# A change to a kernel

A Trainium2 kernel in Tile. Each change is traced through the code before it is run; then its result is given, and at the end why.

## The reference

~~~python
import numpy as np
import jax
import jax.numpy as jnp
def _softmax(x, axis=-1):
    return jax.nn.softmax(x, axis=axis)
def _gelu(x):
    return jax.nn.gelu(x, approximate=True)
def _silu(x):
    return jax.nn.silu(x)
def _sigmoid(x):
    return jax.nn.sigmoid(x)
def _layernorm(x, axis=-1, eps=1e-5):
    m = jnp.mean(x, axis=axis, keepdims=True)
    v = jnp.var(x, axis=axis, keepdims=True)
    return (x - m) / jnp.sqrt(v + eps)
def _scatter_add(tgt, idx, src, axis=0):
    return tgt.at[idx].add(src)
def _segment_sum(src, seg, n):
    return jax.ops.segment_sum(src, seg, n)
kernel_name = 'mk_conv_preact_d2_conv_nchw256_d268d0'
def setup_inputs(seed: int = 0):
    np.random.seed(seed)
    _w = jnp.asarray
    def _rec_inputs():
        import jax
        import jax.numpy as jnp
        _gk = jax.random.key(seed)
        x = 7.22e-05 + 1 * jax.random.normal(jax.random.fold_in(_gk, 1), (32, 256, 32, 32), jnp.float32)
        return x
    x = _rec_inputs()
    def _L0_conv_setup():
        import jax, jax.numpy as jnp
        import numpy as np
        EXP_BITS = 5
        MAN_BITS = 10
        STRIDE = 1
        PAD = 1
        def float_quantize(x, exp_bits=EXP_BITS, man=MAN_BITS):
            emax = 2 ** (exp_bits - 1) - 1
            emin = 1 - emax
            ax = jnp.abs(x)
            e = jnp.floor(jnp.log2(jnp.where(ax > 0, ax, 1.0)))
            e = jnp.clip(e, emin, emax)
            scale = jnp.exp2(e - man)
            q = jnp.round(x / scale) * scale
            maxval = (2.0 - 2.0 ** (-man)) * 2.0 ** emax
            q = jnp.clip(q, -maxval, maxval)
            return jnp.where(ax > 0, q, jnp.zeros_like(x))
        def quant_gemm(a, b):
            return float_quantize(float_quantize(a) @ float_quantize(b))
        def _unfold(x, kh, kw):
            p = jax.lax.conv_general_dilated_patches(x, (kh, kw), (STRIDE, STRIDE), [(PAD, PAD), (PAD, PAD)])
            B, CK, Ho, Wo = p.shape
            a = p.reshape(B, CK, Ho * Wo).transpose(0, 2, 1)
            return (a, Ho, Wo)
        key = jax.random.key(seed)
        k1, k2, k3 = jax.random.split(key, 3)
        B, C, H, W = (32, 256, 32, 32)
        O, K = (256, 3)
        fan_in = C * K * K
        bound = 1.0 / np.sqrt(fan_in)
        x = jax.random.normal(k1, (B, C, H, W), dtype=jnp.float32)
        weight = jax.random.uniform(k2, (O, C, K, K), dtype=jnp.float32, minval=-bound, maxval=bound)
        bias = jax.random.uniform(k3, (O,), dtype=jnp.float32, minval=-bound, maxval=bound)
        return {'x': x, 'weight': weight, 'bias': bias}
    _L0_conv_all = _L0_conv_setup()
    _L0_conv_in = {k: v for k, v in _L0_conv_all.items() if k in ('weight', 'bias', )}
    del _L0_conv_all
    def _L1_conv_setup():
        import jax, jax.numpy as jnp
        import numpy as np
        K = 7
        PAD = 3
        G = 16
        GC = 16
        BN_EPS = 1e-05
        key = jax.random.key(seed)
        ks = jax.random.split(key, 6)
        C = 256
        Cr = C // 4
        O2 = K * K * G
        x = jax.random.normal(ks[0], (4, C, 56, 56), dtype=jnp.float32)
        w1 = jax.random.normal(ks[1], (Cr, C), dtype=jnp.float32) * (1.0 / np.sqrt(C))
        bn_gamma = jnp.ones((Cr,), dtype=jnp.float32)
        bn_beta = jnp.zeros((Cr,), dtype=jnp.float32)
        bn_mean = jax.random.normal(ks[2], (Cr,), dtype=jnp.float32) * 0.1
        bn_var = jax.random.uniform(ks[3], (Cr,), dtype=jnp.float32, minval=0.5, maxval=1.5)
        w2 = jax.random.normal(ks[4], (O2, Cr), dtype=jnp.float32) * (1.0 / np.sqrt(Cr))
        b2 = jnp.zeros((O2,), dtype=jnp.float32)
        return {'x': x, 'w1': w1, 'bn_gamma': bn_gamma, 'bn_beta': bn_beta, 'bn_mean': bn_mean, 'bn_var': bn_var, 'w2': w2, 'b2': b2}
    _L1_conv_all = _L1_conv_setup()
    _L1_conv_in = {k: v for k, v in _L1_conv_all.items() if k in ('w1', 'bn_gamma', 'bn_beta', 'bn_mean', 'bn_var', 'w2', 'b2', )}
    del _L1_conv_all
    return {
        "x": x,
        "L0_conv_weight": _L0_conv_in["weight"],
        "L0_conv_bias": _L0_conv_in["bias"],
        "L1_conv_w1": _L1_conv_in["w1"],
        "L1_conv_bn_gamma": _L1_conv_in["bn_gamma"],
        "L1_conv_bn_beta": _L1_conv_in["bn_beta"],
        "L1_conv_bn_mean": _L1_conv_in["bn_mean"],
        "L1_conv_bn_var": _L1_conv_in["bn_var"],
        "L1_conv_w2": _L1_conv_in["w2"],
        "L1_conv_b2": _L1_conv_in["b2"],
    }
def reference(x, L0_conv_weight, L0_conv_bias, L1_conv_w1, L1_conv_bn_gamma, L1_conv_bn_beta, L1_conv_bn_mean, L1_conv_bn_var, L1_conv_w2, L1_conv_b2):
    import jax
    import jax.numpy as jnp
    def _L0_conv_ref(x, weight, bias):
        import jax, jax.numpy as jnp
        import numpy as np
        EXP_BITS = 5
        MAN_BITS = 10
        STRIDE = 1
        PAD = 1
        def float_quantize(x, exp_bits=EXP_BITS, man=MAN_BITS):
            emax = 2 ** (exp_bits - 1) - 1
            emin = 1 - emax
            ax = jnp.abs(x)
            e = jnp.floor(jnp.log2(jnp.where(ax > 0, ax, 1.0)))
            e = jnp.clip(e, emin, emax)
            scale = jnp.exp2(e - man)
            q = jnp.round(x / scale) * scale
            maxval = (2.0 - 2.0 ** (-man)) * 2.0 ** emax
            q = jnp.clip(q, -maxval, maxval)
            return jnp.where(ax > 0, q, jnp.zeros_like(x))
        def quant_gemm(a, b):
            return float_quantize(float_quantize(a) @ float_quantize(b))
        def _unfold(x, kh, kw):
            p = jax.lax.conv_general_dilated_patches(x, (kh, kw), (STRIDE, STRIDE), [(PAD, PAD), (PAD, PAD)])
            B, CK, Ho, Wo = p.shape
            a = p.reshape(B, CK, Ho * Wo).transpose(0, 2, 1)
            return (a, Ho, Wo)
        B = x.shape[0]
        O, C, kh, kw = weight.shape
        a, Ho, Wo = _unfold(x, kh, kw)
        a2 = a.reshape(B * Ho * Wo, C * kh * kw)
        w2 = weight.reshape(O, -1)
        out = quant_gemm(a2, w2.T) + bias[None, :]
        out = out.reshape(B, Ho * Wo, O).transpose(0, 2, 1)
        return out.reshape(B, O, Ho, Wo)
    def _L1_conv_ref(x, w1, bn_gamma, bn_beta, bn_mean, bn_var, w2, b2):
        import jax, jax.numpy as jnp
        import numpy as np
        K = 7
        PAD = 3
        G = 16
        GC = 16
        BN_EPS = 1e-05
        b, C, H, W = x.shape
        y = jnp.einsum('oc,bchw->bohw', w1, x)
        scale = bn_gamma * jax.lax.rsqrt(bn_var + BN_EPS)
        y = jax.nn.relu(y * scale[None, :, None, None] + (bn_beta - bn_mean * scale)[None, :, None, None])
        w = jnp.einsum('oc,bchw->bohw', w2, y) + b2[None, :, None, None]
        w = w.reshape(b, G, K * K, H, W)
        xp = jnp.pad(x, ((0, 0), (0, 0), (PAD, PAD), (PAD, PAD)))
        patches = jnp.stack([xp[:, :, i:i + H, j:j + W] for i in range(K) for j in range(K)], axis=2)
        patches = patches.reshape(b, G, GC, K * K, H, W)
        out = jnp.einsum('bgkhw,bgckhw->bgchw', w, patches)
        return out.reshape(b, C, H, W)
    def _gn(v, G=32, eps=1e-5):
        B_, C_, H_, W_ = v.shape
        g = v.reshape(B_, G, C_ // G, H_, W_)
        m = jnp.mean(g, axis=(2, 3, 4), keepdims=True)
        s = jnp.var(g, axis=(2, 3, 4), keepdims=True)
        return ((g - m) / jnp.sqrt(s + eps)).reshape(v.shape)
    def _ln_c(v, eps=1e-6):
        m = jnp.mean(v, axis=1, keepdims=True)
        s = jnp.var(v, axis=1, keepdims=True)
        return (v - m) / jnp.sqrt(s + eps)
    def _ln_t(v, eps=1e-5):
        m = jnp.mean(v, axis=-1, keepdims=True)
        s = jnp.var(v, axis=-1, keepdims=True)
        return (v - m) / jnp.sqrt(s + eps)
    def _to_tokens(v):
        B_, C_, H_, W_ = v.shape
        return v.reshape(B_, C_, H_ * W_).transpose(0, 2, 1)
    def _from_tokens(t, like):
        B_, C_, H_, W_ = like.shape
        return t.transpose(0, 2, 1).reshape(B_, C_, H_, W_)
    x = x + _L0_conv_ref(_gn(x), L0_conv_weight, L0_conv_bias)
    x = x + _L1_conv_ref(_gn(x), L1_conv_w1, L1_conv_bn_gamma, L1_conv_bn_beta, L1_conv_bn_mean, L1_conv_bn_var, L1_conv_w2, L1_conv_b2)
    return x
~~~

## The kernel

This version passes the check below.

~~~python
from contextlib import ExitStack
import concourse.bass as bass
import concourse.tile as tile
from concourse import mybir
from concourse.masks import make_identity
from concourse._compat import with_exitstack
F16 = mybir.dt.float16
F32 = mybir.dt.float32
AF = mybir.ActivationFunctionType
ALU = mybir.AluOpType
P = 128
B, C, H, W = 32, 256, 32, 32
N = H * W
NT = 512
RT = NT // W
CH = C // P
K0, PAD0 = 3, 1
K1, PAD1 = 7, 3
TAPS = K1 * K1
CR = 64
G = 16
GC = C // G
GN = 8
SQ = 32
GN_EPS = 1e-5
BN_EPS = 1e-5
F16_MAX = 65504.0
XR = 4
RG = 2
KP = P // RG
TR = RG * XR
SIDES = 2
JC = W // SIDES
K = H // TR
M = K * SIDES
WIN = XR + K1 - 1
WINC = JC + K1 - 1
WINI = JC + PAD1
WB = G * WIN
WPIX = K1 * WB + XR
SW = K1 * G
S = H + 2 * PAD1
T = 4
TW = P // T
PAIR = 3 * GC
PAIRS = G // 2
ROW = S * WPIX
WR = 4
NBAND = 3
SHARE = 4
NPIX = 6
RING = 24
FRONT = -56
LOAD = -63
LEAD = 18
@with_exitstack
def tile_quant_conv_then_involution(
    ctx: ExitStack,
    tc: tile.TileContext,
    x: bass.AP,
    w0: bass.AP,
    bias0: bass.AP,
    w1: bass.AP,
    bn_gamma: bass.AP,
    bn_beta: bass.AP,
    bn_mean: bass.AP,
    bn_var: bass.AP,
    w2: bass.AP,
    b2: bass.AP,
    out: bass.AP,
):
    nc = tc.nc
    PSUM = bass.MemoryType.PSUM
    const = ctx.enter_context(tc.tile_pool(name="const", bufs=1))
    xpool = ctx.enter_context(tc.tile_pool(name="xpool", bufs=5))
    small = ctx.enter_context(tc.tile_pool(name="small", bufs=2))
    work = ctx.enter_context(tc.tile_pool(name="work", bufs=2))
    dram = ctx.enter_context(tc.tile_pool(name="dram", bufs=1, space=bass.MemoryType.DRAM))
    ps_w = ctx.enter_context(tc.tile_pool(name="ps_w", bufs=1, space=PSUM))
    ps_acc = ctx.enter_context(tc.tile_pool(name="ps_acc", bufs=1, space=PSUM))
    ps_c = ctx.enter_context(tc.tile_pool(name="ps_c", bufs=1, space=PSUM))
    ps_m = ctx.enter_context(tc.tile_pool(name="ps_m", bufs=1, space=PSUM))
    def load_x(b):
        xt = xpool.tile([P, CH, N], F32, tag="x", name=f"x_{b}")
        for h in range(CH):
            nc.sync.dma_start(xt[:, h], x[b, h * P : (h + 1) * P])
        return xt
    def rsqrt(v, shape, tag):
        s = small.tile(shape, F32, tag=f"{tag}_s", name=f"{tag}_s")
        nc.scalar.activation(s, v, AF.Sqrt)
        r = small.tile(shape, F32, tag=f"{tag}_r", name=f"{tag}_r")
        nc.vector.reciprocal(r, s)
        t = small.tile(shape, F32, tag=f"{tag}_t", name=f"{tag}_t")
        nc.vector.tensor_mul(t, r, r)
        nc.vector.tensor_mul(t, t, v)
        nc.vector.tensor_scalar(t, t, -0.5, 1.5, ALU.mult, ALU.add)
        o = small.tile(shape, F32, tag=f"{tag}_o", name=f"{tag}_o")
        nc.vector.tensor_mul(o, r, t)
        return o
    x_tiles = {0: load_x(0)}
    ident = const.tile([P, P], F32, name="ident")
    make_identity(nc, ident)
    xq = const.tile([P, CH, H, W], F16, name="xq")
    eps = const.tile([P, 1], F32, name="eps")
    nc.gpsimd.memset(eps, GN_EPS)
    three_halves = const.tile([P, 1], F32, name="three_halves")
    nc.gpsimd.memset(three_halves, 1.5)
    sums_sb = [[[const.tile([P, SQ], F32, name=f"sums_{i}{l}{v}") for v in range(2)] for l in range(2)] for i in range(2)]
    for t in sum(sum(sums_sb, []), []):
        nc.gpsimd.memset(t, 0.0)
    y_sb = [const.tile([P, N // 2], F32, name=f"y_{i}") for i in range(2)]
    bands = [const.tile([P, SIDES, WINC * WB + XR], F32, name=f"band_{i}") for i in range(NBAND)]
    for t in bands[CH:]:
        nc.gpsimd.memset(t, 0.0)
    pixels = [const.tile([P, 2, PAIRS, PAIR], F32, name=f"pixels_{i}") for i in range(NPIX)]
    for t in pixels:
        nc.gpsimd.memset(t, 0.0)
    w_sb = const.tile([P, 2, RING, G, WIN], F32, name="w_sb")
    nc.vector.memset(w_sb, 0.0)
    wd = dram.tile([H, S, WPIX], F32, name="wd")
    acc = [ps_acc.tile([P, RG, NT], F32, name=f"acc_{d}") for d in range(SIDES)]
    wq = const.tile([P, CH, K0 * K0, C], F16, name="wq")
    for kh in range(CH):
        wf = bands[kh].rearrange("p d n -> p (d n)")[:, : K0 * K0 * C].rearrange("p (k c) -> p k c", c=C)
        nc.sync.dma_start(wf, w0[kh * P : (kh + 1) * P])
        nc.vector.tensor_scalar(wq[:, kh], wf, F16_MAX, -F16_MAX, ALU.min, ALU.max)
        nc.gpsimd.memset(bands[kh], 0.0)
    w2_sb = const.tile([P, K1, SW], F32, name="w2_sb")
    for i in range(2):
        nc.sync.dma_start(w2_sb[i * CR : (i + 1) * CR], w2)
    b2_sb = const.tile([P, 2, SW], F32, name="b2_sb")
    for dj in range(K1):
        t, e = divmod(dj, 2)
        nc.sync.dma_start(b2_sb[t * TW : (t + 1) * TW, e], b2[dj].partition_broadcast(TW))
    bias_sb = const.tile([P, CH], F32, name="bias_sb")
    nc.sync.dma_start(bias_sb, bias0.rearrange("(h p) -> p h", p=P))
    w1_sb = const.tile([P, CH, CR], F32, name="w1_sb")
    nc.sync.dma_start(w1_sb, w1.rearrange("(h p) o -> p h o", p=P))
    bn = const.tile([P, 4], F32, name="bn")
    for i, v in enumerate((bn_gamma, bn_beta, bn_mean, bn_var)):
        for r in range(2):
            nc.sync.dma_start(bn[r * CR : (r + 1) * CR, i : i + 1], v.unsqueeze(1))
    bn_ve = const.tile([P, 1], F32, name="bn_ve")
    nc.vector.tensor_scalar(bn_ve, bn[:, 3:4], BN_EPS, None, ALU.add)
    bn_r = rsqrt(bn_ve, [P, 1], "bn")
    bn_scale = const.tile([P, 1], F32, name="bn_scale")
    nc.vector.tensor_mul(bn_scale, bn[:, 0:1], bn_r)
    bn_shift = const.tile([P, 1], F32, name="bn_shift")
    nc.vector.tensor_mul(bn_shift, bn[:, 2:3], bn_scale)
    nc.vector.tensor_sub(bn_shift, bn[:, 1:2], bn_shift)
    for col, cols, at, n in (
        (0, S, K1 * WB, XR),
        (PAD1, PAD1, 0, PAD1 * WB),
        (W, PAD1, (K1 - PAD1) * WB, PAD1 * WB),
    ):
        to = bass.AP(
            tensor=wd.tensor,
            offset=wd.offset + col * WPIX + at,
            ap=[[ROW, H], [WPIX, cols], [1, n]],
        )
        nc.sync.dma_start(to, bands[NBAND - 1][:H, 0, :n].unsqueeze(1).to_broadcast([H, cols, n]))
    class GroupNorm:
        def __init__(self, b, layer):
            self.tiles = list(sums_sb[b % 2][layer])
        def begin(self, parts):
            self.parts = parts
            self.sums = self.tiles.pop(0)
        def add_up(self, src, part, h, n0, n1, func, bias=0.0):
            junk = work.tile([P, N], F16, tag="junk", name="junk", bufs=1)
            i = part * CH + h
            nc.scalar.activation(
                junk[:, n0:n1], src[:, h, n0:n1], func, bias=bias, accum_out=self.sums[:, i : i + 1]
            )
        def group(self):
            if self.parts == 2:
                nc.vector.tensor_add(self.sums[:, :CH], self.sums[:, :CH], self.sums[:, CH : 2 * CH])
            across = small.tile([P, SQ], F32, tag="across", name="across")
            nc.vector.transpose(across, self.sums)
            total = small.tile([P, SQ // GN], F32, tag="total", name="total")
            nc.vector.tensor_reduce(
                total, across.rearrange("p (g r) -> p g r", r=GN), mybir.AxisListType.X, ALU.add
            )
            back = small.tile([P, SQ], F32, tag="back", name="back")
            nc.vector.transpose(back, total.unsqueeze(2).to_broadcast([P, SQ // GN, GN]))
            return back[:, :CH]
        def means(self):
            self.m = small.tile([P, CH], F32, tag="mean", name="mean")
            nc.scalar.mul(self.m, self.group(), -1.0 / (GN * N))
        def squares(self, src):
            self.begin(1)
            for h in range(CH):
                self.add_up(src, 0, h, 0, N, AF.Square, self.m[:, h : h + 1])
        def variances(self):
            pv = self.group()
            self.s = small.tile([P, CH], F32, tag="s", name="s")
            nc.scalar.activation(self.s, pv, AF.Sqrt, bias=eps, scale=1.0 / (GN * N))
            self.ve = small.tile([P, CH], F32, tag="ve", name="ve")
            nc.scalar.activation(self.ve, pv, AF.Identity, bias=eps, scale=1.0 / (GN * N))
        def scales(self):
            self.r = small.tile([P, CH], F32, tag="r", name="r")
            nc.vector.reciprocal(self.r, self.s)
        def finish(self):
            t = small.tile([P, CH], F32, tag="t", name="t")
            nc.scalar.activation(t, self.r, AF.Square)
            w = small.tile([P, CH], F32, tag="w", name="w")
            for h in range(CH):
                nc.scalar.mul(w[:, h : h + 1], t[:, h : h + 1], self.ve[:, h : h + 1])
            u = small.tile([P, CH], F32, tag="u", name="u")
            nc.scalar.activation(u, w, AF.Identity, bias=three_halves, scale=-0.5)
            self.rstd = small.tile([P, CH], F32, tag="rstd", name="rstd")
            self.off = small.tile([P, CH], F32, tag="off", name="off")
            for h in range(CH):
                one = slice(h, h + 1)
                nc.scalar.mul(self.rstd[:, one], u[:, one], self.r[:, one])
                nc.scalar.mul(self.off[:, one], self.m[:, one], self.rstd[:, one])
        def apply(self, h, parts):
            one = slice(h, h + 1)
            for dst, src in parts:
                nc.scalar.activation(dst, src, AF.Identity, bias=self.off[:, one], scale=self.rstd[:, one])
    LATER = 1
    CONV = (9, 0, 9, 0)
    def front(b):
        xt = x_tiles[b]
        def stages(n):
            for _ in range(n):
                yield
        gn = GroupNorm(b, 0)
        gn.begin(1)
        for h in range(CH):
            gn.add_up(xt, 0, h, 0, N, AF.Identity)
            yield
        yield LATER
        gn.means()
        gn.squares(xt)
        yield from stages(3)
        yield LATER
        gn.variances()
        yield
        gn.scales()
        yield
        gn.finish()
        for h in range(CH):
            yield
            gn.apply(h, [(xq[:, h], xt[:, h].rearrange("p (r c) -> p r c", c=W))])
        gn = GroupNorm(b, 1)
        gn.begin(N // NT)
        units = [(nt, mh) for nt in range(N // NT) for mh in range(CH)]
        for s in range(4 * len(units) + 2):
            u, i = divmod(s, 4)
            if u < len(units):
                nt, mh = units[u]
                if i == 0:
                    pc = ps_c.tile([P, NT], F32, tag="pc", name="pc")
                for n in range(sum(CONV[:i]), sum(CONV[: i + 1])):
                    k = n if n < K0 * K0 else CH * K0 * K0 - 1 - n
                    kh, k = n // (K0 * K0), (k + K0 * K0 // 2) % (K0 * K0)
                    di, dj = k // K0 - PAD0, k % K0 - PAD0
                    r0, r1 = max(nt * RT, -di), min((nt + 1) * RT, H - di)
                    c0, c1 = max(0, -dj), min(W, W - dj)
                    nc.tensor.matmul(
                        pc.rearrange("p (r c) -> p r c", c=W)[:, r0 - nt * RT : r1 - nt * RT, c0:c1],
                        wq[:, kh, k, mh * P : (mh + 1) * P],
                        xq[:, kh, r0 + di : r1 + di, c0 + dj : c1 + dj],
                        start=n == 0,
                        stop=n == CH * K0 * K0 - 1,
                    )
            u, i = divmod(s - 3, 4)
            if 0 <= u < len(units) and i < 3:
                nt, mh = units[u]
                cols = slice(nt * NT, (nt + 1) * NT)
                if i == 0:
                    q = work.tile([P, NT], F16, tag="q", name="q", bufs=1)
                    nc.vector.tensor_scalar(q, pc, F16_MAX, -F16_MAX, ALU.min, ALU.max)
                elif i == 1:
                    nc.vector.scalar_tensor_tensor(
                        xt[:, mh, cols], q, bias_sb[:, mh : mh + 1], xt[:, mh, cols], ALU.add, ALU.add
                    )
                else:
                    gn.add_up(xt, nt, mh, nt * NT, (nt + 1) * NT, AF.Identity)
            yield
        yield LATER
        gn.means()
        gn.squares(xt)
        yield from stages(2)
        yield LATER
        gn.variances()
        yield
        gn.scales()
        yield from stages(2)
        gn.finish()
        xn = work.tile([P, CH, N], F32, tag="xn", name=f"xn_{b}", bufs=1)
        for h in range(CH):
            yield
            to = xn[:, h].rearrange("p (k d r j) -> p d k r j", d=SIDES, r=TR, j=JC)
            at = xt[:, h].rearrange("p (k r d j) -> p d k r j", d=SIDES, r=TR, j=JC)
            gn.apply(h, [(to[:, d], at[:, d]) for d in range(SIDES)])
        yield from stages(2)
        py = ps_m.tile([P, NT], F32, tag="m", name="py")
        for r0 in range(0, H, WR):
            cols = slice(r0 // 2 * W, (r0 + WR) // 2 * W)
            for kh in range(CH):
                px = xn[:, kh].rearrange("p (k d r j) -> p k r d j", d=SIDES, r=TR, j=JC)[:, r0 // TR]
                for i in range(2):
                    r = r0 % TR + 2 * i
                    nc.tensor.matmul(
                        py[i * CR : (i + 1) * CR, cols],
                        w1_sb[:, kh, :],
                        px[:, r : r + 2],
                        start=kh == 0,
                        stop=kh == CH - 1,
                    )
        nc.scalar.activation(y_sb[b % 2], py, AF.Relu, bias=bn_shift, scale=bn_scale)
        yield from stages(5)
        for m in range(0, M, 2):
            yield
            pt = ps_m.tile([P, 2, C], F32, tag="m", name="pt")
            for i in range(2):
                for h in range(CH):
                    nc.tensor.transpose(
                        pt[:, i, h * P : (h + 1) * P], xn[:, h, (m + i) * P : (m + i + 1) * P], ident
                    )
            to = pixels[(b * M + m) // 2 % NPIX].rearrange("p i a (v c) -> p (i a) v c", c=GC)
            nc.scalar.copy(to[:, :, ::2], pt.rearrange("p i (a v c) -> p (i a) v c", v=2, c=GC))
            yield
    def weights(b, r0):
        pws = [ps_w.tile([P, 2, 2, SW], F32, tag=f"pw{i}", name=f"pw{i}") for i in range(2)]
        for r in range(2):
            for t in range(T):
                for i in range(2):
                    half = slice(i * CR, (i + 1) * CR)
                    dj = slice(2 * t, min(2 * t + 2, K1))
                    nc.tensor.matmul(
                        pws[i][t * TW : (t + 1) * TW, r, : dj.stop - dj.start],
                        y_sb[b % 2][half, (r0 // 2 + r) * W : (r0 // 2 + r + 1) * W],
                        w2_sb[half, dj],
                        start=True,
                        stop=True,
                    )
        for i in range(2):
            for e in range(2):
                p = P if e == 0 else (K1 // 2) * TW
                for r, rows, d0, d1, at in ring_pieces(b, r0 + 2 * i):
                    to = w_sb[:p, e]
                    to = bass.AP(
                        tensor=to.tensor,
                        offset=to.offset + at * WB + K1 - 1 - d0,
                        ap=[to.ap[0], [WB, rows], [WB - 1, d1 - d0], [WIN, G]],
                    )
                    nc.vector.tensor_tensor(
                        to,
                        pws[i][:p, r : r + rows, e, d0 * G : d1 * G].rearrange("p r (d g) -> p r d g", g=G),
                        b2_sb[:p, e, d0 * G : d1 * G]
                        .unsqueeze(1)
                        .to_broadcast([p, rows, (d1 - d0) * G])
                        .rearrange("p r (d g) -> p r d g", g=G),
                        ALU.add,
                    )
    def ring_pieces(b, r0):
        def place(r, d):
            s = r0 + r + d - PAD1
            return (b * H + s) % RING if 0 <= s < H else None
        def together(d):
            return place(0, d) is not None and place(1, d) == place(0, d) + 1
        pieces = []
        for rows, ok in (
            ((0, 2), together),
            ((0, 1), lambda d: place(0, d) is not None and not together(d)),
            ((1, 1), lambda d: place(1, d) is not None and not together(d)),
        ):
            d = 0
            while d < K1:
                d0 = d
                while d < K1 and ok(d) and place(rows[0], d) == place(rows[0], d0) + d - d0:
                    d += 1
                if d > d0:
                    pieces.append((*rows, d0, d, place(rows[0], d0)))
                else:
                    d += 1
        return pieces
    def scatter(b, k):
        at = (b * H + k * TR) % RING
        for dj in range(K1):
            t, e = divmod(dj, 2)
            to = bass.AP(
                tensor=wd.tensor,
                offset=wd.offset + k * TR * ROW + dj * WPIX + (K1 - 1 - dj) * WB,
                ap=[[WPIX, TW], [ROW, TR], [1, WB]],
            )
            rows = w_sb[t * TW : (t + 1) * TW, e, at : at + TR]
            nc.sync.dma_start(to, rows.rearrange("p s g r -> p s (g r)"))
    def load_bands(b, k):
        band = bands[(b * K + k) % NBAND]
        for i in range(JC):
            j = i // 2 + i % 2 * JC // 2
            src = bass.AP(
                tensor=wd.tensor,
                offset=wd.offset + k * TR * ROW + (j + PAD1) * WPIX,
                ap=[[ROW - 1, TR], [JC * WPIX, SIDES], [1, WPIX]],
            )
            queue = nc.sync if i % SHARE == SHARE - 1 else nc.gpsimd
            queue.dma_start(band[j::JC, :, j * WB : j * WB + WPIX], src)
    def windows(b, m):
        k, d = divmod(m, SIDES)
        for g in range(RG):
            top = k * TR + g * XR - PAD1
            at = acc[d][:, g, : CH * WINI * WIN].rearrange("p (h j r) -> p h j r", h=CH, r=WIN)
            yield g, at, top, max(top, 0), min(top + WIN, H)
    def sums(b, m):
        k, d = divmod(m, SIDES)
        j0 = 0 if d else PAD1
        band = bands[(b * K + k) % NBAND][:, d]
        px = pixels[(b * K + k) % NPIX][:, d]
        for h in range(CH):
            for v in range(2):
                for g, at, top, f, l in windows(b, m):
                    p = slice(g * KP, (g + 1) * KP)
                    of = band[p, g * XR + j0 * WB : g * XR + (j0 + WINI) * WB]
                    of = of.rearrange("p (j g r) -> p j g r", g=G, r=WIN)
                    for t in range(T):
                        a = h * T + t
                        nc.tensor.matmul(
                            at[t * TW : (t + 1) * TW, h, :, f - top : l - top],
                            px[p, a, v * GC : v * GC + TW],
                            of[:, :, 2 * a + v, f - top : l - top],
                            start=(h, v) == (0, 0),
                            stop=(h, v) == (CH - 1, 1),
                        )
    def add_windows(b, m):
        d = m % SIDES
        to = x_tiles[b].rearrange("p h (r c) -> p h r c", c=W)
        j0 = d * (JC - PAD1)
        for g, at, top, f, l in windows(b, m):
            x_at = to[:, :, f:l, j0 : j0 + WINI]
            of = at.rearrange("p h j r -> p h r j")[:, :, f - top : l - top]
            nc.vector.tensor_tensor(x_at, of, x_at, ALU.add)
    def store(b, k):
        cols = slice(k * NT, (k + 1) * NT)
        nc.sync.dma_start(out[b].rearrange("(h p) n -> p h n", p=P)[:, :, cols], x_tiles[b][:, :, cols])
    per = 2 * M
    def due(n, lag):
        b, i = divmod(n - lag, per)
        return (b, i) if 0 <= b < B else (None, None)
    with tc.manual_schedule():
        fronts = {}
        for n in range(FRONT, B * per + 2):
            b, i = due(n, FRONT)
            if i == 0:
                fronts[b] = front(b)
            later = list(fronts)
            for part in range(2):
                for b in list(later):
                    got = next(fronts[b], fronts)
                    if got is fronts:
                        fronts.pop(b)
                    if got is not LATER:
                        later.remove(b)
            b, i = due(n, 0)
            if b is not None and i % 2 == 0:
                sums(b, i // 2)
            b, i = due(n, 1)
            if b is not None and i % 2 == 0:
                add_windows(b, i // 2)
                if i // 2 == M - 1:
                    store(b, 1)
                    x_tiles.pop(b)
            b, i = due(n, 2)
            if b is not None and i == 2 * (M - 1 - SIDES):
                store(b, 0)
            b, i = due(n, -LEAD)
            if b is not None and i % 2 == 0:
                weights(b, i // 2 * WR)
            b, i = due(n, -LEAD + 1)
            if b is not None and i % 2 == 0:
                for k in range(K):
                    if i // 2 == min((k + 1) * TR // WR, H // WR - 1):
                        scatter(b, k)
            b, i = due(n, LOAD)
            if i == 0 and b > 0:
                x_tiles[b] = load_x(b)
            b, i = due(n, 3 - 4 * NBAND)
            if b is not None and i % 4 == 0:
                load_bands(b, i // 4)
_OUT = (B, C, H, W)
def kernel(**inputs):
    import numpy as np
    import concourse.bacc as bacc
    from concourse.bass_utils import run_bass_kernel_spmd
    v = {name: np.asarray(a) for name, a in inputs.items()}
    w2 = v["L1_conv_w2"].reshape(G, K1, K1, CR).transpose(3, 2, 1, 0).reshape(CR, K1, K1 * G)
    b2 = v["L1_conv_b2"].reshape(G, K1, K1).transpose(2, 1, 0).reshape(K1, K1 * G)
    laid_out = {
        "x": v["x"].reshape(B, C, N),
        "w0": v["L0_conv_weight"].transpose(1, 2, 3, 0).reshape(C, K0 * K0, C),
        "bias0": v["L0_conv_bias"],
        "w1": v["L1_conv_w1"].T,
        "bn_gamma": v["L1_conv_bn_gamma"],
        "bn_beta": v["L1_conv_bn_beta"],
        "bn_mean": v["L1_conv_bn_mean"],
        "bn_var": v["L1_conv_bn_var"],
        "w2": w2,
        "b2": b2,
    }
    nc = bacc.Bacc("TRN2", target_bir_lowering=False, num_devices=1)
    arrays, args = {}, []
    for name, a in laid_out.items():
        a = np.ascontiguousarray(a)
        arrays[f"in_{name}"] = a
        args.append(nc.dram_tensor(f"in_{name}", a.shape, mybir.dt.from_np(a.dtype), kind="ExternalInput").ap())
    args.append(nc.dram_tensor("out_0", (B, C, N), F32, kind="ExternalOutput").ap())
    with tile.TileContext(nc) as tc:
        tile_quant_conv_then_involution(tc, *args)
    r = run_bass_kernel_spmd(nc, [arrays], core_ids=[0])
    return r.results[0]["out_0"].reshape(_OUT)
~~~

## The check

Each version is built for the chip and then run in the instruction-level simulator with its race detector on. The run must end, and the outputs must be finite and agree with the reference within bounds. A version can fail by a data race, a semaphore race, a deadlock, NaN or inf, wrong values, a read of memory that it has not written, or a refusal by the build. The simulator fills memory that was never written with NaN and refuses most reads of bytes that still belong to an earlier tile. Tile gives a tile its slot at its first write; tiles of one tag take their slots in the order in which the code first writes them, while other ready work may be reordered; a deadlock over slots is found when the kernel is built. The race detector takes semaphore waits and drains, with what follows from them, as order. Queue order serves between TensorE's matmuls and transposes, except in the row-tile case below; on another engine it does not order a compute instruction's write after an earlier compute instruction's read, whatever the distance. It also counts as data races, when nothing orders them, two engines on one PSUM bank and 32-partition quadrant, reads included; two matmuls from different row tiles of one tiling mode into one bank and quadrant; and two Pool instructions in which different Q7 cores both read or both write the same 16 partitions, the cores being counted from each operand's start partition. A wait on an engine's compute instruction covers its earlier compute instructions. Most reads of SBUF or PSUM bytes last written under another tensor's name are refused, padding included.

## Change 1, to the kernel above

~~~diff
--- before.py
+++ after.py
@@ -37,14 +37,14 @@
 WINC = JC + K1 - 1
 WINI = JC + PAD1
 WB = G * WIN
-WPIX = K1 * WB + XR
+WBP = WB + XR
+RUN = TR * WB
+SLOT = W + 1
 SW = K1 * G
-S = H + 2 * PAD1
 T = 4
 TW = P // T
 PAIR = 3 * GC
 PAIRS = G // 2
-ROW = S * WPIX
 WR = 4
 NBAND = 3
 SHARE = 4
@@ -108,8 +108,8 @@
     sums_sb = [[[const.tile([P, SQ], F32, name=f"sums_{i}{l}{v}") for v in range(2)] for l in range(2)] for i in range(2)]
     for t in sum(sum(sums_sb, []), []):
         nc.gpsimd.memset(t, 0.0)
-    y_sb = [const.tile([P, N // 2], F32, name=f"y_{i}") for i in range(2)]
-    bands = [const.tile([P, SIDES, WINC * WB + XR], F32, name=f"band_{i}") for i in range(NBAND)]
+    y_sb = const.tile([P, N // 2], F32, name="y")
+    bands = [const.tile([P, WINC, SIDES, WBP], F32, name=f"band_{i}") for i in range(NBAND)]
     for t in bands[CH:]:
         nc.gpsimd.memset(t, 0.0)
     pixels = [const.tile([P, 2, PAIRS, PAIR], F32, name=f"pixels_{i}") for i in range(NPIX)]
@@ -117,11 +117,11 @@
         nc.gpsimd.memset(t, 0.0)
     w_sb = const.tile([P, 2, RING, G, WIN], F32, name="w_sb")
     nc.vector.memset(w_sb, 0.0)
-    wd = dram.tile([H, S, WPIX], F32, name="wd")
+    wd = dram.tile([K, K1, SLOT, RUN], F32, name="wd")
     acc = [ps_acc.tile([P, RG, NT], F32, name=f"acc_{d}") for d in range(SIDES)]
     wq = const.tile([P, CH, K0 * K0, C], F16, name="wq")
     for kh in range(CH):
-        wf = bands[kh].rearrange("p d n -> p (d n)")[:, : K0 * K0 * C].rearrange("p (k c) -> p k c", c=C)
+        wf = bands[kh].rearrange("p c d n -> p (c d n)")[:, : K0 * K0 * C].rearrange("p (k c) -> p k c", c=C)
         nc.sync.dma_start(wf, w0[kh * P : (kh + 1) * P])
         nc.vector.tensor_scalar(wq[:, kh], wf, F16_MAX, -F16_MAX, ALU.min, ALU.max)
         nc.gpsimd.memset(bands[kh], 0.0)
@@ -148,17 +148,6 @@
     bn_shift = const.tile([P, 1], F32, name="bn_shift")
     nc.vector.tensor_mul(bn_shift, bn[:, 2:3], bn_scale)
     nc.vector.tensor_sub(bn_shift, bn[:, 1:2], bn_shift)
-    for col, cols, at, n in (
-        (0, S, K1 * WB, XR),
-        (PAD1, PAD1, 0, PAD1 * WB),
-        (W, PAD1, (K1 - PAD1) * WB, PAD1 * WB),
-    ):
-        to = bass.AP(
-            tensor=wd.tensor,
-            offset=wd.offset + col * WPIX + at,
-            ap=[[ROW, H], [WPIX, cols], [1, n]],
-        )
-        nc.sync.dma_start(to, bands[NBAND - 1][:H, 0, :n].unsqueeze(1).to_broadcast([H, cols, n]))
     class GroupNorm:
         def __init__(self, b, layer):
             self.tiles = list(sums_sb[b % 2][layer])
@@ -293,8 +282,8 @@
             yield
             to = xn[:, h].rearrange("p (k d r j) -> p d k r j", d=SIDES, r=TR, j=JC)
             at = xt[:, h].rearrange("p (k r d j) -> p d k r j", d=SIDES, r=TR, j=JC)
-            gn.apply(h, [(to[:, d], at[:, d]) for d in range(SIDES)])
-        yield from stages(2)
+            gn.apply(h, [(to[:, SIDES - 1 - d], at[:, d, :, :, ::-1]) for d in range(SIDES)])
+        yield from stages(3)
         py = ps_m.tile([P, NT], F32, tag="m", name="py")
         for r0 in range(0, H, WR):
             cols = slice(r0 // 2 * W, (r0 + WR) // 2 * W)
@@ -309,8 +298,8 @@
                         start=kh == 0,
                         stop=kh == CH - 1,
                     )
-        nc.scalar.activation(y_sb[b % 2], py, AF.Relu, bias=bn_shift, scale=bn_scale)
-        yield from stages(5)
+        nc.scalar.activation(y_sb, py, AF.Relu, bias=bn_shift, scale=bn_scale)
+        yield from stages(4)
         for m in range(0, M, 2):
             yield
             pt = ps_m.tile([P, 2, C], F32, tag="m", name="pt")
@@ -331,7 +320,7 @@
                     dj = slice(2 * t, min(2 * t + 2, K1))
                     nc.tensor.matmul(
                         pws[i][t * TW : (t + 1) * TW, r, : dj.stop - dj.start],
-                        y_sb[b % 2][half, (r0 // 2 + r) * W : (r0 // 2 + r + 1) * W],
+                        y_sb[half, (r0 // 2 + r) * W : (r0 // 2 + r + 1) * W],
                         w2_sb[half, dj],
                         start=True,
                         stop=True,
@@ -383,22 +372,23 @@
             t, e = divmod(dj, 2)
             to = bass.AP(
                 tensor=wd.tensor,
-                offset=wd.offset + k * TR * ROW + dj * WPIX + (K1 - 1 - dj) * WB,
-                ap=[[WPIX, TW], [ROW, TR], [1, WB]],
+                offset=wd.offset + (k * K1 + K1 - 1 - dj) * SLOT * RUN,
+                ap=[[RUN, TW], [1, RUN]],
             )
             rows = w_sb[t * TW : (t + 1) * TW, e, at : at + TR]
-            nc.sync.dma_start(to, rows.rearrange("p s g r -> p s (g r)"))
+            nc.sync.dma_start(to, rows.rearrange("p s g r -> p (s g r)"))
     def load_bands(b, k):
         band = bands[(b * K + k) % NBAND]
         for i in range(JC):
             j = i // 2 + i % 2 * JC // 2
             src = bass.AP(
                 tensor=wd.tensor,
-                offset=wd.offset + k * TR * ROW + (j + PAD1) * WPIX,
-                ap=[[ROW - 1, TR], [JC * WPIX, SIDES], [1, WPIX]],
+                offset=wd.offset + (k * K1 * SLOT + j + PAD1) * RUN,
+                ap=[[WB - 1, TR], [JC * RUN, K1 * SIDES], [1, WBP]],
             )
+            c = JC - 1 - j
             queue = nc.sync if i % SHARE == SHARE - 1 else nc.gpsimd
-            queue.dma_start(band[j::JC, :, j * WB : j * WB + WPIX], src)
+            queue.dma_start(band[j::JC, c : c + K1].rearrange("p c d n -> p (c d) n"), src)
     def windows(b, m):
         k, d = divmod(m, SIDES)
         for g in range(RG):
@@ -408,14 +398,13 @@
     def sums(b, m):
         k, d = divmod(m, SIDES)
         j0 = 0 if d else PAD1
-        band = bands[(b * K + k) % NBAND][:, d]
-        px = pixels[(b * K + k) % NPIX][:, d]
+        band = bands[(b * K + k) % NBAND][:, j0 : j0 + WINI, SIDES - 1 - d]
+        px = pixels[(b * K + k) % NPIX][:, SIDES - 1 - d]
         for h in range(CH):
             for v in range(2):
                 for g, at, top, f, l in windows(b, m):
                     p = slice(g * KP, (g + 1) * KP)
-                    of = band[p, g * XR + j0 * WB : g * XR + (j0 + WINI) * WB]
-                    of = of.rearrange("p (j g r) -> p j g r", g=G, r=WIN)
+                    of = band[p, :, g * XR : g * XR + WB].rearrange("p j (g r) -> p j g r", r=WIN)
                     for t in range(T):
                         a = h * T + t
                         nc.tensor.matmul(
~~~

### Trace

**Step 1. The diff by hunk.**
- Constants: `WBP` = 164, `RUN` = 1280, `SLOT` = 33. `S`, `WPIX` and `ROW` are removed.
- `y_sb`: one tile instead of two. `bands`: `[P, 22, 2, 164]`.
- `wd`: `[4, 7, 33, 1280]` in DRAM. `wf` views a band as "p (c d n)".
- The three margin DMAs that zeroed parts of `wd` are removed.
- `xn`: written with sides swapped and columns reversed. One stage is added before `py`.
- The `y_sb` activation loses its index, and one stage is removed after it.
- `weights` reads the single `y_sb`.
- `scatter`: one 1280-element run per partition. `load_bands`: new source and destination patterns.
- `sums`: band and pixel side are `SIDES - 1 - d`.

**Step 2. Space.** An old band was 2·(3520+4)·4 = 28192 B per partition. A new one is 22·2·164·4 = 28864 B. Three bands add 2016 B, and the dropped `y` tile returns 512·4 = 2048 B. The net change is -32 B. The `wf` view needs 2304 of 7216 elements, which fits.

**Step 3. Can the single `y_sb` be overwritten too early?** A `LATER` yield costs no trip, because part 1 continues in the same `n`. The plain yields before `py` are 2+3+1+1+2 = 9, then 18 for the conv loop (27), 2 (29), 1 (30), 2 (32), 2 (34) and 3 (37). The write is at n = 16b-56+37 = 16b-19. `weights(b-1, 28)` is issued at 16(b-1)-18+14 = 16b-20, and `weights(b, 0)` at 16b-18. Program order is therefore last read, write, first read, and Tile adds the waits for the tile's dependencies. The first pixel stage still follows 42 yields (37+4+1, before 36+5+1), so the reuse of `xn` and of tag `m` keeps its place.

**Step 4. Scatter.** The target is `(k*7 + 6-dj)*33*1280` with `[[1280,32],[1,1280]]`. Column partition j of plane q = 6-dj goes to slot j. For each q, slots 0 to 31 are written. The source `w_sb[..., at:at+8]` is 8·160 = 1280 contiguous elements. `at` is a multiple of 8 below 24, so the run never wraps. Slot 32 of each plane is not a target.

**Step 5. The load's bounds.** The source offset is `(k*231 + j+3)*1280`, with row step 159, 14 steps of 16 slots and runs of 164. The last row starts at 7·159 = 1113 and ends at 1277 ≤ 1280, so a run stays inside its slot. The largest slot is 15+3+208 = 226 < 231, so even k=3 stays in `wd`. Source and destination are both `[8, 14, 164]`.

**Step 6. Which weight arrives?** Step 2q+d reads linear slot j+3+32q+16d = 33q + (j+3+16d-q), which is plane q, mirrored output column j+16d+3-q. With q = 6-dj that is input + dj - 3. Unmirrored, an output p takes input p+dj-3; with both replaced by 31 minus themselves, the output is input + dj - 3. These agree. The destination column is 15-j+q, in 0..21, the same set for each partition every time, so the memset zeros elsewhere survive.

**Step 7. Is the mirror consistent to the output?** `xn` has side 1-d from side d with `::-1`, so its column is 31-c. `py`, the weights and the pixels follow it. For d=0, `sums` takes band side 1, columns 3..21, hence mirrored outputs 34-C = 31..13, real 0..18. `add_windows` adds at 0..18. For d=1, side 0 and columns 0..18 give mirrored 18..0, real 13..31, and the addition starts at 13. Pixels use the same side. The values agree.

**Step 8. Row shift.** Partition row r starts at 160r-r, and `sums` adds 4 for group 1, which leaves a shift of r%4 ≤ 3. Taps occupy positions 0..6 of each WIN of 10, and 7..9 stay zero. A shifted read therefore meets the previous group's or row's zeros. For r=0 the shift is 0. The removed XR tail is no longer needed for values.

**Step 9. Who writes every byte that the load reads?** The column j+3+16d-q ranges from -3 to 34. Columns -3 and -2 fall on slots 30 and 31 of plane q-1, and 33 and 34 on slots 0 and 1 of plane q+1; these are written by the same k's scatters. Columns -1 and 32 fall on slot 32. On the first load, k=0, i=11 gives j = 5+8 = 13, and step n=1 reads slot 13+3+16 = 32. Step 4 shows targets 0..31 only. The other `scatter` calls start at multiples of 33 slots and also span 32. The margin DMAs, the only other writers of `wd`, are gone. These bytes are never written, for any k and any b.

**Step 10. Do those bytes reach a matmul?** Column 32 lands at band side 1, column 2; column -1 at side 0, column 19. `sums` uses 3..21 of side 1 and 0..18 of side 0. No product takes them, so they do not spoil the output. The DMA read itself remains: `queue.dma_start(...)` copies 164 unwritten elements per row into a band. The check names a read of unwritten memory as a failure without requiring that it reach a result. The removed DMAs also filled right-hand blocks that no matmul used.

**Step 11. Order and operands.** `scatter(b,k)` is issued at 16b-13, -9, -5, -3 and `load_bands(b,k)` at 16b-9, -5, -1, +3, each after its scatter. The load of band index I is at 4I-9, after the last sums of I-3 at 4I-10. The activation input has three free dimensions and a step of -1; the Trainium skill (SBUF page) describes later dimensions as element steps along the partition, and this one stays inside the row. Accumulator banks and row tiles are unchanged.

**Step 12. Weighing.** The arithmetic, mirror, timing and space hold. The one fault found is certain on every schedule: slot 32 of `wd` is read by the first image's band load with no writer. The forecast is a refusal for reading never-written memory. The remaining chance of passing rests on the simulator letting a DMA carry unused NaN bytes.

Verdict before the run: it reads memory that it has not written, or goes out of bounds (chance of passing: 36 in 100).

### Result

The version produced NaN or inf.

~~~text
NonfiniteError: wd_129 has 1312 nan elements, 7.142857142857142%
~~~

## Trying a fix

Step 9 found this fault: slot 32 of each plane of `wd` has no writer. The message's 1312 elements are 8·164, one of the 14 slot steps in a [8, 14, 164] band load, hence its 7.142857142857142%. A repair must zero those 28 slots before the first load.

~~~diff
--- before.py
+++ after.py
@@ -149,4 +149,10 @@
     nc.vector.tensor_mul(bn_shift, bn[:, 2:3], bn_scale)
     nc.vector.tensor_sub(bn_shift, bn[:, 1:2], bn_shift)
+    to = bass.AP(
+        tensor=wd.tensor,
+        offset=wd.offset + W * RUN,
+        ap=[[SLOT * RUN, K * K1], [1, RUN]],
+    )
+    nc.sync.dma_start(to, bands[NBAND - 1].rearrange("p c d n -> p (c d n)")[: K * K1, :RUN])
     class GroupNorm:
         def __init__(self, b, layer):
~~~

The 28 runs of 1280 zeros fill slot 32 of every plane, and no scatter touches that slot, so every later load finds it written. The source, `bands[NBAND - 1]`, is already zeroed and holds 7216 elements per partition; its first load must wait for this read. No tile or space is added. The remaining risk is a value or order fault in the mirrored layout, which the NaN stop kept from being tested. Chance of passing: 88 in 100.

The patched version passed the check.

The run confirms that zeros in slot 32 let every band load pass and that the mirrored layout gives agreeing values; the patched version was not run on a chip. The patch supplies the missing writer and leaves the outputs' arithmetic alone. As no matmul uses the bytes it fills, it only quiets the check: by the code, the outputs on a chip would be the same with or without it. It gives up a little of the change: one set-up DMA returns, and loads that read slot 32 wait for it. The try said that a repair must zero the slots before the first load. That is too strict: each slot 32 that a load reads must be written before the first load that reads it, and loads that leave slot 32 out would also remove the unwritten read.

## Why change 1 failed

The deciding rule comes from the check: never-written memory holds NaN, and the result shows that a DMA's source is tested even where no matmul uses the bytes. Before the change, the three margin DMAs wrote those bytes of the loads' source that the scatters left out. By the code, a chip would copy stale bytes and never multiply them, so the outputs did not depend on them.

The trace in hindsight. The cause was right. The failure was forecast as a refusal of a never-written read, while the run reported it as NaN in `wd`. Step 9 decided it. Its example, i=11 with j=13, does read slot 32, but i=0, issued earlier, already reads slot 131, which is slot 32 of plane 3. Step 10 correctly kept those columns out of every product. The result settles step 12's doubt: a DMA may not carry unused NaN here. Steps 3, 7 and 11 on `y_sb`, the mirror and the load order fit the patched version, which keeps those lines and passed.

To carry over. When a DRAM scratch layout gains a padding slot and its initial fills are removed, enumerate every slot the strided load touches, including blocks no matmul uses, and name a writer for each.
